# A change to a kernel

A Trainium2 kernel in Tile. Each change is traced through the code before it is run; then its result is given, and at the end why.

## The inputs

From the reference program:

~~~python
kernel_name = 'mk_gnn_resnorm_d1_gnn_r8_304728'
_drawn_inputs = setup_inputs
def setup_inputs(seed: int=0):
    np.random.seed(seed)
    _w = jnp.asarray
    def _rec_inputs():
        import jax
        import jax.numpy as jnp
        _gk = jax.random.key(seed)
        x = -0.000202 + 1 * jax.random.normal(jax.random.fold_in(_gk, 1), (12500, 64), jnp.float32)
        src = jax.random.randint(jax.random.fold_in(_gk, 2), (400000,), 0, 12500, jnp.int32)
        dst = jax.random.randint(jax.random.fold_in(_gk, 3), (400000,), 0, 12500, jnp.int32)
        _o = jnp.argsort(dst, stable=True)
        src = src[_o]
        dst = dst[_o]
        edge_attr_16 = 0.000196303 + 1.00016 * jax.random.normal(jax.random.fold_in(_gk, 11), (400000, 16), jnp.float32)
        return (x, src, dst, edge_attr_16)
    x, src, dst, edge_attr_16 = _rec_inputs()
    def _L0_gnn_setup():
        import jax, jax.numpy as jnp
        import numpy as np
        N_NODES = 12500
        N_EDGES = 200000
        HIDDEN = 64
        EDGE_DIM = 16
        key = jax.random.key(seed)
        ks = jax.random.split(key, 9)
        x = jax.random.normal(ks[0], (N_NODES, HIDDEN), dtype=jnp.float32)
        edge_index = jax.random.randint(ks[1], (2, N_EDGES), 0, N_NODES, dtype=jnp.int32)
        edge_attr = jax.random.normal(ks[2], (N_EDGES, EDGE_DIM), dtype=jnp.float32)
        s1 = 1.0 / np.sqrt(HIDDEN * 2 + EDGE_DIM)
        s2 = 1.0 / np.sqrt(HIDDEN)
        s3 = 1.0 / np.sqrt(HIDDEN * 2)
        W1 = jax.random.uniform(ks[3], (HIDDEN * 2 + EDGE_DIM, HIDDEN), jnp.float32, -s1, s1)
        b1 = jax.random.uniform(ks[4], (HIDDEN,), jnp.float32, -s1, s1)
        W2 = jax.random.uniform(ks[5], (HIDDEN, HIDDEN), jnp.float32, -s2, s2)
        b2 = jax.random.uniform(ks[6], (HIDDEN,), jnp.float32, -s2, s2)
        W3 = jax.random.uniform(ks[7], (HIDDEN * 2, HIDDEN), jnp.float32, -s3, s3)
        b3 = jax.random.uniform(ks[8], (HIDDEN,), jnp.float32, -s3, s3)
        return {'x': x, 'edge_index': edge_index, 'edge_attr': edge_attr, 'W1': W1, 'b1': b1, 'W2': W2, 'b2': b2, 'W3': W3, 'b3': b3}
    _L0_gnn_all = _L0_gnn_setup()
    _L0_gnn_in = {k: v for k, v in _L0_gnn_all.items() if k in ('W1', 'b1', 'W2', 'b2', 'W3', 'b3')}
    del _L0_gnn_all
    return {'x': x, 'src': src, 'dst': dst, 'edge_attr_16': edge_attr_16, 'L0_gnn_W1': _L0_gnn_in['W1'], 'L0_gnn_b1': _L0_gnn_in['b1'], 'L0_gnn_W2': _L0_gnn_in['W2'], 'L0_gnn_b2': _L0_gnn_in['b2'], 'L0_gnn_W3': _L0_gnn_in['W3'], 'L0_gnn_b3': _L0_gnn_in['b3']}
def setup_inputs(seed=0):
    import zlib
    import numpy as np
    out = dict(_drawn_inputs(seed))
    spreads = {}
    factors = {}
    for name, (base, spread) in spreads.items():
        noise = np.random.default_rng([zlib.crc32(name.encode()), seed]).standard_normal(out[name].shape)
        drawn = base * np.exp(spread * noise) if base else spread * noise
        out[name] = jnp.asarray(drawn.astype(out[name].dtype))
    for name, factor in factors.items():
        out[name] = (out[name] * factor).astype(out[name].dtype)
    return out
~~~

## The kernel

This version passes the check below.

~~~python
from contextlib import ExitStack
import concourse.bass as bass
import concourse.tile as tile
from concourse import mybir
from concourse.bass import ds
from concourse.masks import make_identity
from concourse._compat import with_exitstack
F32 = mybir.dt.float32
BF16 = mybir.dt.bfloat16
I32 = mybir.dt.int32
U8 = mybir.dt.uint8
AF = mybir.ActivationFunctionType
OP = mybir.AluOpType
AX = mybir.AxisListType
PSUM = bass.MemoryType.PSUM
DRAM = bass.MemoryType.DRAM
ENG = mybir.EngineType
P = 128
G = 4
CT = 24
OT = 8
S = 48
SCT = 240
AHEAD = 3
RAW = 12
TABLES = 7
ACOLS = (32, 32)
VCOLS = (40, 32)
ROWS = 16
LOADS = 8
XBASE = (0, 64 << 18)
XADDR = 36864
LAG = CT * P // 32
U = 125
NACC = 4
GAHEAD = 2
@with_exitstack
def kernel_body(
    ctx: ExitStack,
    tc: tile.TileContext,
    x: bass.AP,
    xt: bass.AP,
    src_c: bass.AP,
    src_row: bass.AP,
    dst_c: bass.AP,
    dst_row: bass.AP,
    attr_t: bass.AP,
    dst_2: bass.AP,
    attr_2: bass.AP,
    base: bass.AP,
    w1: bass.AP,
    b1: bass.AP,
    w2: bass.AP,
    b2: bass.AP,
    w3: bass.AP,
    b3: bass.AP,
    out: bass.AP,
    edges: int,
):
    nc = tc.nc
    N, D = x.shape
    const = ctx.enter_context(tc.tile_pool(name="const", bufs=1))
    dram = ctx.enter_context(tc.tile_pool(name="dram", bufs=1, space=DRAM))
    pa = dram.tile([N, D], F32, name="pa")
    badi = const.tile([1, 1], I32, name="badi")
    ident = const.tile([P, P], F32, name="ident")
    make_identity(nc, ident)
    with ExitStack() as inner:
        windows(inner, tc, ident, badi, pa, x, xt, src_c, src_row, dst_c, dst_row, attr_t, dst_2, attr_2, base, w1, b1, w2, b2, w3, b3, out, edges)
    flag = nc.values_load(badi[0:1, 0:1], min_val=0, max_val=2 * P,
                          skip_runtime_bounds_check_because="a count of partitions")
    with tc.If(flag > 0):
        general(tc, ident, x, xt, src_c, dst_c, dst_row, attr_t, w1, b1, w2, b2, w3, b3, out, edges)
def windows(ctx, tc, ident, badi, pa, x, xt, src_c, src_row, dst_c, dst_row, attr_t, dst_2, attr_2, base, w1, b1, w2, b2, w3, b3, out, edges):
    nc = tc.nc
    N, D = x.shape
    NP = xt.shape[1]
    A = attr_t.shape[0]
    TILES = edges // P
    NO = base.shape[1]
    assert 2 * (S + A) == P and N + S <= NP
    E = 2 * S
    const = ctx.enter_context(tc.tile_pool(name="fconst", bufs=1))
    fast = ctx.enter_context(tc.tile_pool(name="fast", bufs=1))
    scp = ctx.enter_context(tc.tile_pool(name="scp", bufs=3))
    srcs = {}
    def sources(k, part=None):
        n = min(SCT, TILES - k * SCT)
        if k not in srcs:
            srcs[k] = scp.tile([P, SCT], I32, name="sc")
        p = part or slice(0, n)
        nc.sync.dma_start(srcs[k][:, p], src_c[:, k * SCT + p.start:k * SCT + p.stop])
    sources(0, slice(0, CT))
    bi = fast.tile([1, NO], I32, name="bi")
    nc.sync.dma_start(bi, base)
    w1ab = const.tile([D, 2, D], F32, name="w1ab")
    nc.sync.dma_start(w1ab, w1[0:2 * D, :].rearrange("(s k) m -> k s m", k=D))
    dc = fast.tile([P, TILES], I32, name="dc")
    nc.sync.dma_start(dc[:, :CT], dst_c[:, :CT])
    left = const.tile([1, D], F32, name="left")
    nc.scalar.dma_start(left, b2.rearrange("(o k) -> o k", o=1))
    w1d = const.tile([P, P], F32, name="w1d")
    nc.vector.memset(w1d, 0.0)
    b1s = const.tile([P, 1], F32, name="b1s")
    w2d = const.tile([P, P], F32, name="w2d")
    nc.vector.memset(w2d, 0.0)
    w3s = const.tile([P, D], F32, name="w3s")
    for s in range(2):
        h = slice(s * D, (s + 1) * D)
        nc.scalar.dma_start(w1d[h, h], w1[0:D, :])
        nc.scalar.dma_start(b1s[h, :], b1.rearrange("(k o) -> k o", o=1))
    XC = 2048
    xs = fast.tile([P, NP], F32, name="xs")
    def resident(s, c):
        w = min(XC, NP - c)
        nc.scalar.dma_start(xs[s * D:(s + 1) * D, c:c + w], xt[:, c:c + w])
    resident(0, 0)
    for s in range(2):
        h = slice(s * D, (s + 1) * D)
        nc.scalar.dma_start(w2d[h, h], w2)
    resident(0, XC)
    w3x = const.tile([D, D], F32, name="w3x")
    b3r = const.tile([1, G, D], F32, name="b3r")
    b2p = const.tile([3, D], BF16, name="b2p")
    for s in range(3):
        part = const.tile([1, D], BF16, name=f"part{s}")
        nc.vector.tensor_copy(part, left)
        if s < 2:
            nc.vector.tensor_tensor(left, left, part, op=OP.subtract)
        nc.scalar.dma_start(b2p[s:s + 1, :], part)
    b2r = const.tile([3, OT, D], BF16, name="b2r")
    one3 = const.tile([3, P], BF16, name="one3")
    nc.vector.memset(one3, 1.0)
    ones = const.tile([1, P], F32, name="ones")
    nc.vector.memset(ones, 1.0)
    onec = const.tile([P, 1], F32, name="onec")
    nc.vector.memset(onec, 1.0)
    zero = const.tile([P, 1], F32, name="zero")
    nc.vector.memset(zero, 0.0)
    mis = ctx.enter_context(tc.tile_pool(name="mis", bufs=2, space=PSUM))
    def table(c):
        n = min(8 * P, N - c)
        ps = mis.tile([P, 8, D], F32, name="mm")
        k = (n + P - 1) // P
        for i in range(k):
            o = c + i * P
            nc.tensor.matmul(ps[:, i, :], xs[0:D, o:o + P], w1ab[:, 0, :], start=True, stop=True)
        j = c // (8 * P) % RB
        t = v[:, 2 * j:2 * j + 2].rearrange("p a i d -> p (a i) d")
        nc.scalar.copy(t[:, :k], ps[:, :k])
        f = n // P
        if f:
            nc.scalar.dma_start(pa[c:c + f * P, :].rearrange("(i p) d -> p i d", p=P), t[:, :f])
        if n % P:
            nc.scalar.dma_start(pa[c + f * P:c + n, :], t[:n % P, f, :])
    agg = fast.tile([P, NP], F32, name="agg")
    bf = fast.tile([1, NO], F32, name="bf")
    nc.vector.tensor_copy(bf, bi)
    rowi = fast.tile([P, S], I32, name="rowi")
    nc.gpsimd.iota(rowi, pattern=[[1, S]], base=0, channel_multiplier=0)
    coli = fast.tile([P, 1], I32, name="coli")
    nc.gpsimd.iota(coli, pattern=[[0, 1]], base=0, channel_multiplier=1)
    colf = fast.tile([P, 2], F32, name="colf")
    nc.vector.tensor_copy(colf[:, 0:1], coli)
    nc.vector.tensor_scalar(colf[:, 1:2], colf[:, 0:1], float(S), None, op0=OP.is_ge)
    mask = fast.tile([P, P], F32, name="mask")
    nc.vector.memset(mask[:, :D], 0.0)
    nc.vector.memset(mask[:, D:], 1.0)
    nc.vector.tensor_scalar(mask, mask, colf[:, 1:2], None, op0=OP.is_equal)
    nc.vector.tensor_scalar(colf[:, 1:2], colf[:, 1:2], -float(S), None, op0=OP.mult)
    nc.vector.tensor_tensor(colf[:, 0:1], colf[:, 0:1], colf[:, 1:2], op=OP.add)
    wb = fast.tile([P, NO], F32, name="wb")
    wps = ctx.enter_context(tc.tile_pool(name="wps", bufs=1, space=PSUM))
    wrow = wps.tile([P, 512], F32, name="wrow")
    wn, row = wrow[:, :NO], wrow[:, NO:NO + S]
    nc.vector.tensor_copy(row, rowi)
    pb = mis.tile([P, NO], F32, name="mm")
    nc.tensor.matmul(pb, ones, bf, start=True, stop=True)
    nc.vector.tensor_copy(wb, pb)
    nc.vector.tensor_scalar(wn, pb, colf[:, 0:1], None, op0=OP.add)
    rel = dc.bitcast(F32)
    def relative(a, b):
        f = b // OT * OT
        if f > a:
            nc.vector.tensor_tensor(rel[:, a:f].rearrange("p (c t) -> p c t", t=OT),
                                    dc[:, a:f].rearrange("p (c t) -> p c t", t=OT),
                                    wb[:, a // OT:f // OT, None].to_broadcast([P, (f - a) // OT, OT]), op=OP.subtract)
        if f < b:
            nc.vector.tensor_scalar(rel[:, f:b], dc[:, f:b], wb[:, NO - 1:NO], None, op0=OP.subtract)
    w1bb = fast.tile([D, 2, D], F32, name="w1bb")
    nc.vector.tensor_copy(w1bb, w1ab[:, 1:2, :].to_broadcast([D, 2, D]))
    xw = []
    for k in range(3):
        t = fast.tile([P, P], F32, name=f"xw{k}")
        nc.vector.memset(t, 0.0)
        for q in range(2):
            nc.sync.dma_start(t[E + q * A:E + (q + 1) * A, q * D:(q + 1) * D], w1[2 * D:2 * D + A, :])
        xw.append(t)
    octs = []
    for c in range(-(-TILES // CT)):
        t1 = min(TILES, (c + 1) * CT)
        octs += [(c, t, min(OT, t1 - t), t == c * CT, t + OT >= t1) for t in range(c * CT, t1, OT)]
    with tc.tile_pool(name="gat", bufs=AHEAD + 2) as gat, tc.tile_pool(name="drp", bufs=2) as drp, \
            tc.tile_pool(name="hot", bufs=2) as hot, \
            tc.tile_pool(name="ehp", bufs=5) as ehp, \
            tc.tile_pool(name="work", bufs=2) as work, tc.tile_pool(name="win", bufs=3) as win, \
            tc.tile_pool(name="ps1", bufs=2, space=PSUM) as ps1, \
            tc.tile_pool(name="ps2", bufs=2, space=PSUM) as ps2, \
            tc.tile_pool(name="psa", bufs=1, space=PSUM) as psa, \
            tc.tile_pool(name="cx", bufs=4) as cx, tc.tile_pool(name="cxi", bufs=3) as cxi, \
            tc.tile_pool(name="rx", bufs=2) as rx, tc.tile_pool(name="rxi", bufs=2) as rxi, \
            tc.tile_pool(name="nx", bufs=2) as nx, tc.tile_pool(name="nv", bufs=1) as nv:
        got, loaded, made = {}, {}, {}
        RATE = sum(ACOLS) + sum(VCOLS)
        pairs = []
        while True:
            o = RAW + -(-2 * P * (len(pairs) + 1) // RATE) + 1
            if o >= len(octs) - 1:
                break
            pairs.append(o)
        cols, indices = {}, {}
        xb = xs.bitcast(U8)
        def pieces(o, eng, part):
            if o < RAW:
                return
            lo = (o - RAW) * RATE
            if eng == ENG.Activation:
                lo, n = lo + sum(ACOLS[:part]), ACOLS[part]
            else:
                lo, n = lo + sum(ACOLS) + sum(VCOLS[:part]), VCOLS[part]
            hi = lo + n
            while lo < hi:
                j, e0 = lo // (2 * P), lo % (2 * P)
                if j >= len(pairs):
                    return
                n = min(hi - lo, P - e0 % P, LOADS)
                yield j, e0, n
                lo += n
        ahead = {}
        def addresses(eng, j, e0, n):
            s = e0 // P
            _, regs = nc.values_load_multi_w_load_instructions(
                indices[j][0:1, e0:e0 + n], engines=(eng,), min_val=XBASE[s] + XADDR,
                max_val=XBASE[s] + XADDR + 4 * (N - 1), skip_runtime_bounds_check_because="src names a node")
            return regs
        def columns(o, eng, part):
            batch = list(pieces(o, eng, part))
            coming = batch + list(pieces(o + part, eng, 1 - part))[:1]
            for i, (j, e0, n) in enumerate(batch):
                regs = ahead.pop((eng, j, e0), None) or addresses(eng, j, e0, n)
                if i + 1 < len(coming) and i + 1 < len(batch):
                    ahead[(eng, *coming[i + 1][:2])] = addresses(eng, *coming[i + 1])
                if pairs[j] not in cols:
                    cols[pairs[j]] = cx.tile([P, P], F32, name="cx")
                t = cols[pairs[j]].bitcast(U8)
                s = e0 // P
                h = slice(s * D, (s + 1) * D)
                for e, r in zip(range(e0 % P, e0 % P + n), regs):
                    to, frm = t[h, 4 * e:4 * e + 4], xb[h, ds(r - (XBASE[s] + XADDR), 4)]
                    if eng == ENG.DVE:
                        nc.vector.tensor_reduce(to, frm[:, :, None], AX.X, OP.max)
                    else:
                        nc.scalar.copy(to, frm)
            if len(coming) > len(batch):
                ahead[(eng, *coming[-1][:2])] = addresses(eng, *coming[-1])
        rpairs = []
        while True:
            o = RAW + -(-2 * P * (len(rpairs) + 1) // ROWS) + 1
            if o >= len(octs) - 1:
                break
            rpairs.append(o)
        single, rindex = {}, {}
        pab = pa[:, :].bitcast(U8).rearrange("n d -> (n d)")
        def rows(o):
            lo = (o - RAW) * ROWS
            j, e0 = lo // (2 * P), lo % (2 * P)
            if o < RAW or j >= len(rpairs):
                return
            if e0 == 0:
                single[rpairs[j]] = rx.tile([P, 2, D], F32, name="rx")
            t = single[rpairs[j]].bitcast(U8)
            _, regs = nc.values_load_multi_w_load_instructions(
                rindex[j][0:1, e0:e0 + ROWS], engines=(ENG.SP,), min_val=0, max_val=4 * D * (N - 1),
                skip_runtime_bounds_check_because="src names a node")
            for e, r in zip(range(e0, e0 + ROWS), regs):
                nc.sync.dma_start(t[e % P:e % P + 1, e // P, :], pab[ds(r, 4 * D)].rearrange("(o n) -> o n", o=1))
        def rbegun(o):
            j = (o - RAW) * ROWS // (2 * P)
            return o >= RAW and (o - RAW) * ROWS % (2 * P) == 0 and j < len(rpairs), j
        def rload(o):
            yes, j = rbegun(o)
            if yes:
                rindex[j] = rxi.tile([1, 2 * P], I32, name="rxi")
                e = (octs[rpairs[j]][1] + 2) * P
                nc.sync.dma_start(rindex[j], src_row[:, e:e + 2 * P])
        def raddress(o):
            yes, j = rbegun(o)
            if yes:
                nc.vector.tensor_scalar(rindex[j], rindex[j], 4.0 * D, None, op0=OP.mult)
        def begun(o):
            first, behind = -(-(o - RAW) * RATE // (2 * P)), -(-(o + 1 - RAW) * RATE // (2 * P))
            return range(max(0, first), max(0, min(behind, len(pairs))))
        def index(o):
            for j in begun(o):
                t = cxi.tile([1, 2 * P], I32, name="cxi")
                e = octs[pairs[j]][1] * P
                nc.sync.dma_start(t, src_row[:, e:e + 2 * P])
                indices[j] = t
        def address(o):
            for j in begun(o):
                t = indices[j]
                for s in range(2):
                    h = slice(s * P, (s + 1) * P)
                    nc.vector.tensor_scalar(t[:, h], t[:, h], 4.0, float(XBASE[s] + XADDR), op0=OP.mult, op1=OP.add)
        winrow, winreg = {}, {}
        sums = psa.tile([P, 4, S], F32, name="pg")
        def gather(o):
            c, t0, n, first, last = octs[o]
            ga = gat.tile([P, OT, D], F32, name="ga")
            sc = srcs[t0 // SCT][:, t0 % SCT:]
            if n % 2:
                nc.vector.memset(ga[:, n, :], 0.0)
            for i in range(n):
                if o in (pairs, rpairs)[i // 2 % 2] and i < 4:
                    continue
                nc.gpsimd.indirect_dma_start(
                    out=ga[:, i, :], out_offset=None, in_=x if o < RAW else pa[:, :],
                    in_offset=bass.IndirectOffsetOnAxis(ap=sc[:, i:i + 1], axis=0))
            got[o] = ga
        def bases(eng, o):
            n = min(4, NO - o)
            _, regs = nc.values_load_multi_w_load_instructions(
                bi[0:1, o:o + n], engines=(eng,), min_val=0, max_val=N - 1,
                skip_runtime_bounds_check_because="dst names a node")
            for i in range(n):
                winreg[eng, o + i] = regs[i]
        def window_load(o):
            if o % 4 == 0:
                bases(ENG.SP, o)
            xr = win.tile([D, 2, S], F32, name="xr")
            frm = xt[:, ds(winreg.pop((ENG.SP, o)), S)]
            nc.sync.dma_start(xr, frm[:, None, :].to_broadcast([D, 2, S]))
            winrow[o] = xr
        def window_product(o):
            pw = mis.tile([P, P], F32, name="mm")
            nc.tensor.matmul(pw[:E, :], winrow[o].rearrange("k s w -> k (s w)"), w1bb.rearrange("k s m -> k (s m)"),
                             start=True, stop=True)
            winrow[o] = pw
        def window_copy(o):
            nc.vector.tensor_tensor(xw[o % 3][:E, :], winrow.pop(o)[:E, :], mask[:E, :], op=OP.mult)
        def load(c, o0=0, o1=CT // OT):
            if c not in loaded:
                loaded[c] = (drp.tile([E, CT // 2 * P], I32, name="dr"), hot.tile([P, CT // 2 * P], F32, name="oh"))
            dr, oh = loaded[c]
            e = slice(o0 * OT // 2 * P, o1 * OT // 2 * P)
            d = slice(c * CT // 2 * P + e.start, c * CT // 2 * P + e.stop)
            for k in range(2):
                nc.sync.dma_start(dr[k * S:(k + 1) * S, e], dst_2[k:k + 1, d].to_broadcast([S, e.stop - e.start]))
            nc.sync.dma_start(oh[E:, e], attr_2[:, d])
        hots = {}
        def compare_dst(o):
            c, t0, n, first, last = octs[o]
            n2 = n + n % 2
            dr, oh = loaded[c]
            e = o % 3 * OT // 2 * P
            w = n2 // 2 * P
            oh = oh[:, e:e + w]
            nc.vector.tensor_tensor(oh[:E, :], dr[:, e:e + w], wn[:E, o:o + 1].to_broadcast([E, w]), op=OP.is_equal)
            hots[o] = [oh]
        def compare_nodes(o):
            c, t0, n, first, last = octs[o]
            eh = ehp.tile([P, OT, S], F32, name="eh")
            nc.vector.tensor_tensor(eh[:, :n], row[:, None, :].to_broadcast([P, n, S]),
                                    rel[:, t0:t0 + n, None].to_broadcast([P, n, S]), op=OP.is_equal)
            hots[o].append(eh)
        def first_layer(o):
            c, t0, n, first, last = octs[o]
            n2 = n + n % 2
            k = n2 // 2
            ga = got.pop(o)
            oh, eh = hots.pop(o)
            p1 = ps1.tile([P, OT // 2, P], F32, name="p1")
            nc.tensor.matmul(p1[:, :k], xw[o % 3], oh, start=True, stop=False, skip_group_check=True)
            if o < RAW:
                pt = mis.tile([P, OT // 2, P], F32, name="mm")
                for i in range(k):
                    nc.tensor.matmul(pt[:, i, :], ga[:, 2 * i:2 * i + 2, :].rearrange("p s d -> p (s d)"), ident,
                                     start=True, stop=True)
                xg = work.tile([P, OT // 2, P], F32, name="m")
                nc.vector.tensor_copy(xg[:, :k], pt[:, :k])
                nc.tensor.matmul(p1[:, :k], w1d, xg[:, :k], start=False, stop=True, skip_group_check=True)
            if o in pairs:
                nc.tensor.matmul(p1[:, 0, :], w1d, cols.pop(o), start=False, stop=False, skip_group_check=True)
            for i in range(1 if o in pairs else 0, k if o >= RAW else 0):
                g2 = single.pop(o) if o in rpairs and i == 1 else ga[:, 2 * i:2 * i + 2, :]
                nc.tensor.matmul(p1[:, i, :], g2.rearrange("p s d -> p (s d)"), ident,
                                 start=False, stop=(i == k - 1), skip_group_check=True)
            columns(o, ENG.Activation, 0)
            h = work.tile([P, OT // 2, P], F32, name="h")
            nc.scalar.activation(h[:, :k], p1[:, :k], AF.Silu, bias=b1s)
            made[o] = h, eh
        def second_layer(o):
            c, t0, n, first, last = octs[o]
            n2 = n + n % 2
            k = n2 // 2
            h, eh = made.pop(o)
            p2 = ps2.tile([P, OT, D], F32, name="p2")
            nc.tensor.matmul(p2[:, :n2, :], one3, b2r[:, :n2, :], start=True, stop=False, skip_group_check=True)
            for i in range(k):
                nc.tensor.matmul(p2[:, 2 * i:2 * i + 2, :].rearrange("p s d -> p (s d)"), h[:, i, :], w2d,
                                 start=False, stop=(i == k - 1), skip_group_check=True)
            columns(o + 1, ENG.Activation, 1)
            m = work.tile([P, OT, D], F32, name="m")
            nc.scalar.activation(m[:, :n2], p2[:, :n2], AF.Silu)
            made[o] = m, eh
        def add_up(o):
            c, t0, n, first, last = octs[o]
            m, eh = made.pop(o)
            pg = sums[:, o % 4, :]
            for i in range(n):
                s = i % 2
                nc.tensor.matmul(pg[s * D:(s + 1) * D, :], m[:, i, :], eh[:, i, :],
                                 start=(i < 2), stop=(i >= n - 2), skip_group_check=True)
        def add_window(o):
            a = agg[:, ds(winreg.pop((ENG.DVE, o)), S)]
            nc.vector.tensor_tensor(a, a, sums[:, o % 4, :], op=OP.add)
        groups = [(c, min(G * P, N - c)) for c in range(0, N, G * P)]
        NG = len(groups)
        RB = 6
        v = nv.tile([P, 2 * RB, G, D], F32, name="v")
        mv = nv.tile([P, NG * G, 2], F32, name="mv")
        rstd = nv.tile([P, NG * G], F32, name="rstd")
        eps = nv.tile([P, 1], F32, name="eps")
        LP = 10
        nodes = {}
        def node_load(q):
            c, n = groups[q]
            xa = nx.tile([P, G, D], F32, name="xa")
            nc.sync.dma_start(xa[:n // G], x[c:c + n, :].rearrange("(p i) d -> p i d", i=G))
            nodes[q] = [xa]
        def node_product(q):
            c, n = groups[q]
            p = n // G
            assert p * G == n
            po = mis.tile([P, G, D], F32, name="mm")
            av = agg[:, c:c + n].rearrange("k (p i) -> k i p", i=G)
            xv = xs[0:D, c:c + n].rearrange("k (p i) -> k i p", i=G)
            nc.tensor.matmul(po[:p], ones[:, :p], b3r, start=True, stop=False, skip_group_check=True)
            for i in range(G):
                nc.tensor.matmul(po[:p, i, :], xv[:, i], w3x, start=False, stop=False, skip_group_check=True)
                nc.tensor.matmul(po[:p, i, :], av[:, i], w3s, start=False, stop=(i == G - 1), skip_group_check=True)
            nodes[q].append(po)
        def node_silu(q):
            p = groups[q][1] // G
            z = nx.tile([P, G, D], F32, name="z")
            nc.scalar.activation(z[:p], nodes[q][1][:p], AF.Silu)
            nodes[q].append(z)
        def node_stats(q):
            p = groups[q][1] // G
            xa, po, z = nodes.pop(q)
            vq = v[:p, q % (2 * RB)]
            nc.vector.tensor_add(vq, xa[:p], z[:p])
            st = nx.tile([P, G, 6], F32, name="st")
            for i in range(G):
                nc.vector.bn_stats(st[:p, i, :], vq[:, i, :])
                nc.vector.bn_aggr(mv[:p, q * G + i, :], st[:p, i, :])
        def root(q0, q1):
            nc.scalar.activation(rstd[:, q0 * G:q1 * G], mv[:, q0 * G:q1 * G, 1], AF.Sqrt, bias=eps)
        def inverse(q0, q1):
            nc.vector.reciprocal(rstd[:, q0 * G:q1 * G], rstd[:, q0 * G:q1 * G])
        def divide(q):
            p = groups[q][1] // G
            vq = v[:p, q % (2 * RB)]
            for i in range(G):
                j = q * G + i
                nc.vector.tensor_scalar(vq[:, i, :], vq[:, i, :], mv[:p, j, 0:1], rstd[:p, j:j + 1],
                                        op0=OP.subtract, op1=OP.mult)
        def store(q):
            c, n = groups[q]
            nc.sync.dma_start(out[c:c + n, :].rearrange("(p i) d -> p i d", i=G), v[:n // G, q % (2 * RB)])
        STEP = CT * P * N // edges
        due = [-(-(c + n + LAG) // STEP) for c, n in groups]
        NCH = octs[-1][0] + 1
        lead = {c: o for o, (c, t, n, first, last) in enumerate(octs) if first}
        todo = {}
        def later(o, f, *a):
            todo.setdefault(min(o, NO), []).append((f, a))
        early = sum(d < NCH for d in due)
        batches = [(q, min(q + RB, early - 1)) for q in range(0, early - 1, RB)]
        rest = early - 1
        for q in range(early):
            o = lead[due[q]] + 3 if q < rest else NO
            later(o - 1, node_load, q)
            later(o, node_product, q)
            later(o, node_silu, q)
            later(o + 2, node_stats, q)
        for q0, q1 in batches:
            o = lead[due[q1 - 1]] + 3
            later(o + 3, root, q0, q1)
            later(o + 4, inverse, q0, q1)
            for r in range(q1 - q0):
                later(o + 4 + 2 * r, divide, q0 + r)
                later(o + 5 + 2 * r, store, q0 + r)
        for o in range(min(AHEAD, NO)):
            gather(o)
        window_load(0)
        window_product(0)
        window_copy(0)
        load(0, 0, 1)
        load(0, 1, 3)
        window_load(1)
        window_load(2)
        relative(0, CT)
        lims = nv.tile([P, 2, LP], F32, name="lims")
        tables = list(range(0, N, 8 * P))
        cuts = [SCT] + [min(t + 46 * OT, TILES) for t in range(SCT, TILES, 46 * OT)]
        per = -(-len(tables) // TABLES)
        parts = list(range(0, NP, XC))
        with tc.manual_schedule(engines={ENG.PE, ENG.Activation, ENG.DVE, ENG.SP}):
            compare_dst(0)
            compare_nodes(0)
            for o in range(NO + 1):
                if o == 0:
                    sources(0, slice(CT, SCT))
                    nc.sync.dma_start(dc[:, CT:SCT], dst_c[:, CT:SCT])
                for k in parts[3 * o - 3:3 * o] if o else []:
                    n = min(XC, NP - k)
                    nc.scalar.activation(agg[:, k:k + n], zero.to_broadcast([P, n]), AF.Copy)
                if o < 2:
                    for c in parts[2:5] if o == 0 else parts[5:]:
                        resident(0, c)
                if o == 3:
                    for s in range(2):
                        nc.scalar.dma_start(w3s[s * D:(s + 1) * D, :], w3[D:2 * D, :])
                    nc.scalar.dma_start(w3x, w3[0:D, :])
                    nc.scalar.dma_start(b3r, b3.rearrange("(o i k) -> o i k", o=1, i=1).to_broadcast([1, G, D]))
                if o == 8:
                    nc.scalar.dma_start(dc[:, SCT:], dst_c[:, SCT:])
                if o == RAW:
                    nc.vector.memset(mv, 1.0)
                    nc.vector.memset(eps, 1e-5)
                if 5 <= o < 5 + (len(parts) + 1) // 2:
                    for c in parts[(o - 5) * 2:(o - 4) * 2]:
                        resident(1, c)
                index(o + 3)
                rload(o + 3)
                if o % (SCT // OT) == 6 and (o // (SCT // OT) + 1) * SCT < TILES:
                    sources(o // (SCT // OT) + 1)
                if o + AHEAD < NO:
                    gather(o + AHEAD)
                if o + 2 < NO and octs[o + 2][3] and o + 2:
                    load(octs[o + 2][0])
                if o + 3 < NO:
                    window_load(o + 3)
                if o + 1 < NO:
                    window_product(o + 1)
                if o % 4 == 2:
                    bases(ENG.DVE, o - 2)
                if o >= 4:
                    add_window(o - 4)
                if o + 1 < NO:
                    compare_dst(o + 1)
                columns(o, ENG.DVE, 0)
                if o < NO:
                    first_layer(o)
                if o == 0:
                    nc.vector.tensor_copy(b2r, b2p[:, None, :].to_broadcast([3, OT, D]))
                if o + 1 < NO:
                    window_copy(o + 1)
                    compare_nodes(o + 1)
                columns(o, ENG.DVE, 1)
                if o == 1:
                    relative(CT, SCT)
                if 10 <= o < 9 + len(cuts):
                    relative(cuts[o - 10], cuts[o - 9])
                if 30 <= o < 30 + 2 * LP and o % 2 == 0:
                    k = (o - 30) // 2
                    part = rel[:, k * TILES // LP:(k + 1) * TILES // LP]
                    nc.vector.tensor_reduce(lims[:, 0, k:k + 1], part, AX.X, OP.min)
                    nc.vector.tensor_reduce(lims[:, 1, k:k + 1], part, AX.X, OP.max)
                if o >= 1:
                    for c in tables[(o - 1) * per:o * per]:
                        table(c)
                if o >= 2:
                    add_up(o - 2)
                if o >= 1:
                    second_layer(o - 1)
                address(o + 2)
                raddress(o + 2)
                rows(o)
                if o < NO:
                    for f, a in todo.get(o, []):
                        f(*a)
        evi = xs.bitcast(I32)[:, :3 * NCH]
        nc.gpsimd.iota(evi, pattern=[[STEP, NCH], [0, 3]], base=0, channel_multiplier=0)
        lag = xs[:, 3 * NCH:3 * NCH + NO]
        nc.vector.tensor_tensor(lag, evi[:, :NO], wb, op=OP.subtract)
        lim = nv.tile([P, 3], F32, name="lim")
        nc.vector.tensor_reduce(lim[:, 0:1], lims[:, 0, :], AX.X, OP.min)
        nc.vector.tensor_reduce(lim[:, 1:2], lims[:, 1, :], AX.X, OP.max)
        nc.vector.tensor_reduce(lim[:, 2:3], lag, AX.X, OP.max)
        bad = nv.tile([P, 3], F32, name="bad")
        nc.vector.tensor_scalar(bad[:, 0:1], lim[:, 0:1], 0.0, None, op0=OP.is_lt)
        nc.vector.tensor_scalar(bad[:, 1:2], lim[:, 1:2], float(S - 1), None, op0=OP.is_gt)
        nc.vector.tensor_scalar(bad[:, 2:3], lim[:, 2:3], float(LAG), None, op0=OP.is_gt)
        pc = mis.tile([1, 3], F32, name="mm")
        nc.tensor.matmul(pc, onec, bad, start=True, stop=True)
        bs = nv.tile([1, 1], F32, name="bs")
        nc.vector.tensor_reduce(bs, pc, AX.X, OP.add)
        nc.vector.tensor_copy(badi, bs)
        add_up(NO - 1)
        for o in range(NO - 3, NO):
            add_window(o)
        for f, a in todo.get(NO, []):
            f(*a)
        for q in range(early, NG):
            node_load(q)
            node_product(q)
            node_silu(q)
            node_stats(q)
        root(rest, NG)
        inverse(rest, NG)
        for q in range(rest, NG):
            divide(q)
            store(q)
@with_exitstack
def general(ctx, tc, ident, x, xt, src_c, dst_c, dst_row, attr_t, w1, b1, w2, b2, w3, b3, out, edges):
    nc = tc.nc
    N, D = x.shape
    A = attr_t.shape[0]
    turns = edges // (U * P)
    assert turns * U * P == edges
    ROWS = N + P
    dram = ctx.enter_context(tc.tile_pool(name="gdram", bufs=1, space=DRAM))
    const = ctx.enter_context(tc.tile_pool(name="gconst", bufs=1))
    pa = dram.tile([N, D], F32, name="gpa")
    pb = dram.tile([N, D], F32, name="gpb")
    accs = [dram.tile([ROWS, D], F32, name=f"acc{k}") for k in range(NACC)]
    w1ab = const.tile([D, 2, D], F32, name="gw1ab")
    nc.sync.dma_start(w1ab, w1[0:2 * D, :].rearrange("(s k) m -> k s m", k=D))
    w1c = const.tile([A, D], F32, name="w1c")
    nc.sync.dma_start(w1c, w1[2 * D:2 * D + A, :])
    b1c = const.tile([D, 1], F32, name="b1c")
    nc.sync.dma_start(b1c, b1.rearrange("(k o) -> k o", o=1))
    w2b = const.tile([D + 1, D], F32, name="w2b")
    nc.sync.dma_start(w2b[0:D, :], w2)
    nc.sync.dma_start(w2b[D:D + 1, :], b2.rearrange("(o k) -> o k", o=1))
    w3x = const.tile([D, D], F32, name="gw3x")
    nc.sync.dma_start(w3x, w3[0:D, :])
    w3b = const.tile([D + 1, D], F32, name="w3b")
    nc.sync.dma_start(w3b[0:D, :], w3[D:2 * D, :])
    nc.sync.dma_start(w3b[D:D + 1, :], b3.rearrange("(o k) -> o k", o=1))
    before = const.tile([P, P], F32, name="before")
    col = const.tile([P, P], I32, name="col")
    nc.gpsimd.iota(col, pattern=[[1, P]], base=0, channel_multiplier=-1)
    nc.vector.tensor_scalar(before, col, 0.0, None, op0=OP.is_lt)
    spare = const.tile([P, 1], F32, name="spare")
    sparei = const.tile([P, 1], I32, name="sparei")
    nc.gpsimd.iota(sparei, pattern=[[0, 1]], base=N, channel_multiplier=1)
    nc.vector.tensor_copy(spare, sparei)
    ht = []
    for k in range(3):
        h = const.tile([D + 1, G * P], F32, name=f"ht{k}")
        nc.vector.memset(h[D:D + 1, :], 1.0)
        ht.append(h)
    node_groups = [(c, min(G * P, N - c)) for c in range(0, N, G * P)]
    def tiles(c, n):
        return [(i, min(P, n - i * P)) for i in range((n + P - 1) // P)]
    with tc.tile_pool(name="gpre", bufs=3) as pre, tc.tile_pool(name="zero", bufs=1) as zp, \
            tc.tile_pool(name="gpre_ps", bufs=4, space=PSUM) as pps:
        width = ROWS * D // P
        assert width * P == ROWS * D
        zero = zp.tile([P, width], F32, name="zero")
        nc.gpsimd.memset(zero, 0.0)
        for a in accs:
            nc.scalar.dma_start(bass.AP(tensor=a.tensor, offset=a.offset, ap=[[width, P], [1, width]]), zero)
        for c, n in node_groups:
            xc = pre.tile([D, G * P], F32, name="gxc")
            nc.sync.dma_start(xc[:, :n], xt[:, c:c + n])
            ps = pps.tile([P, G, 2 * D], F32, name="gps")
            t = pre.tile([P, G, 2 * D], F32, name="gt")
            for i, p in tiles(c, n):
                nc.tensor.matmul(ps[:p, i, :], xc[:, i * P:i * P + p], w1ab.rearrange("k s m -> k (s m)"),
                                 start=True, stop=True)
                nc.vector.tensor_copy(t[:p, i], ps[:p, i])
                r = slice(c + i * P, c + i * P + p)
                nc.sync.dma_start(pa[r, :], t[:p, i, :D])
                nc.sync.dma_start(pb[r, :], t[:p, i, D:])
    groups = [(t, min(G, U - t)) for t in range(0, U, G)]
    with tc.tile_pool(name="turn", bufs=1) as turn, tc.tile_pool(name="ggat", bufs=GAHEAD + 2) as gat, \
            tc.tile_pool(name="gwork", bufs=2) as work, tc.tile_pool(name="sums", bufs=3) as sums, \
            tc.tile_pool(name="gps1", bufs=2, space=PSUM) as ps1, \
            tc.tile_pool(name="gps2", bufs=2, space=PSUM) as ps2, \
            tc.tile_pool(name="gps3", bufs=2, space=PSUM) as ps3:
        with tc.For_i(0, turns, 1) as it:
            si = turn.tile([P, U], I32, name="si")
            nc.sync.dma_start(si, src_c[:, ds(it * U, U)])
            di = turn.tile([P, U], I32, name="di")
            nc.sync.dma_start(di, dst_c[:, ds(it * U, U)])
            df = turn.tile([P, U], F32, name="df")
            nc.vector.tensor_copy(df, di)
            off = turn.tile([P, U], F32, name="goff")
            nc.vector.tensor_scalar(off, df, spare, -1.0, op0=OP.subtract, op1=OP.mult)
            got, done = {}, {}
            def gather(g):
                t0, n = groups[g]
                ga = gat.tile([P, G, D], F32, name="gga")
                gb = gat.tile([P, G, D], F32, name="gb")
                for i in range(n):
                    for o, table, ix in ((ga, pa, si), (gb, pb, di)):
                        nc.gpsimd.indirect_dma_start(
                            out=o[:, i, :], out_offset=None, in_=table[:, :],
                            in_offset=bass.IndirectOffsetOnAxis(ap=ix[:, t0 + i:t0 + i + 1], axis=0))
                at = gat.tile([A, G * P], F32, name="at")
                e = it * (U * P) + t0 * P
                nc.sync.dma_start(at[:, :n * P], attr_t[:, ds(e, n * P)])
                dr = gat.tile([P, G * P], I32, name="gdr")
                nc.sync.dma_start(dr[:, :n * P], dst_row[:, ds(e, n * P)].to_broadcast([P, n * P]))
                got[g] = ga, gb, at, dr
            def compute(g):
                t0, n = groups[g]
                ga, gb, at, dr = got.pop(g)
                w = n * P
                same = work.tile([P, G, P], F32, name="same")
                nc.vector.tensor_tensor(same[:, :n], dr.rearrange("p (g e) -> p g e", g=G)[:, :n],
                                        df[:, t0:t0 + n, None].to_broadcast([P, n, P]), op=OP.is_equal)
                earlier = work.tile([P, G, P], F32, name="earlier")
                nc.vector.tensor_tensor(earlier[:, :n], same[:, :n],
                                        before[:, None, :].to_broadcast([P, n, P]), op=OP.mult)
                cnt = work.tile([P, G], F32, name="cnt")
                nc.vector.tensor_reduce(cnt[:, :n], earlier[:, :n], AX.X, OP.add)
                move = work.tile([P, G], F32, name="move")
                nc.vector.scalar_tensor_tensor(move[:, :n], cnt[:, :n], 0.0, off[:, t0:t0 + n],
                                               op0=OP.is_gt, op1=OP.mult)
                ix = sums.tile([P, G], I32, name="ix")
                nc.vector.tensor_tensor(ix[:, :n], move[:, :n], df[:, t0:t0 + n], op=OP.add)
                p1 = ps1.tile([D, G * P], F32, name="gp1")
                nc.tensor.matmul(p1[:, :w], w1c, at[:, :w], start=True, stop=False, skip_group_check=True)
                for i in range(n):
                    c = slice(i * P, (i + 1) * P)
                    nc.tensor.matmul(p1[:, c], ga[:, i, :], ident, start=False, stop=False, skip_group_check=True)
                    nc.tensor.matmul(p1[:, c], gb[:, i, :], ident, start=False, stop=(i == n - 1),
                                     skip_group_check=True)
                h = ht[g % len(ht)]
                nc.scalar.activation(h[0:D, :w], p1[:, :w], AF.Silu, bias=b1c)
                p2 = ps2.tile([P, G, D], F32, name="gp2")
                for i in range(n):
                    nc.tensor.matmul(p2[:, i, :], h[:, i * P:(i + 1) * P], w2b, start=True, stop=True)
                m = work.tile([P, G, D], F32, name="gm")
                nc.scalar.activation(m[:, :n], p2[:, :n], AF.Silu)
                p3 = ps3.tile([P, G, D], F32, name="p3")
                for i in range(n):
                    nc.tensor.matmul(p3[:, i, :], same[:, i, :], m[:, i, :], start=True, stop=True)
                s = sums.tile([P, G, D], F32, name="s")
                nc.scalar.copy(s[:, :n], p3[:, :n])
                done[g] = s, ix
            def scatter(g):
                t0, n = groups[g]
                s, ix = done.pop(g)
                for i in range(n):
                    nc.gpsimd.indirect_dma_start(
                        out=accs[(t0 + i) % NACC][:, :],
                        out_offset=bass.IndirectOffsetOnAxis(ap=ix[:, i:i + 1], axis=0),
                        in_=s[:, i, :], in_offset=None, compute_op=OP.add)
            for g in range(min(GAHEAD, len(groups))):
                gather(g)
            for g in range(len(groups)):
                if g + GAHEAD < len(groups):
                    gather(g + GAHEAD)
                compute(g)
                if g:
                    scatter(g - 1)
            scatter(len(groups) - 1)
    with tc.tile_pool(name="ld", bufs=3) as ld, tc.tile_pool(name="nw", bufs=3) as nw, \
            tc.tile_pool(name="np1", bufs=3, space=PSUM) as np1, \
            tc.tile_pool(name="np2", bufs=3, space=PSUM) as np2:
        NG = len(node_groups)
        v = const.tile([P, NG, G, D], F32, name="gv")
        mv = const.tile([P, NG * G, 2], F32, name="gmv")
        nc.vector.memset(mv, 1.0)
        for k, (c, n) in enumerate(node_groups):
            xc = ld.tile([D, G * P], F32, name="gxn")
            nc.sync.dma_start(xc[:, :n], xt[:, c:c + n])
            pt = np1.tile([D, G * P], F32, name="pt")
            po = np2.tile([P, G, D], F32, name="gpo")
            h = ht[k % len(ht)]
            for i, p in tiles(c, n):
                r = slice(c + i * P, c + i * P + p)
                parts = []
                for q in range(NACC):
                    a = ld.tile([P, D], F32, name=f"a{q}")
                    nc.sync.dma_start(a[:p], accs[q][r, :])
                    parts.append(a)
                for q in range(1, NACC):
                    nc.vector.tensor_add(parts[0][:p], parts[0][:p], parts[q][:p])
                e = slice(i * P, i * P + p)
                nc.tensor.transpose(pt[:, e], parts[0][:p, :], ident[:p, :p])
                nc.scalar.copy(h[0:D, e], pt[:, e])
                nc.tensor.matmul(po[:p, i, :], xc[:, e], w3x, start=True, stop=False)
                nc.tensor.matmul(po[:p, i, :], h[:, e], w3b, start=False, stop=True)
                z = nw.tile([P, D], F32, name="gz")
                nc.scalar.activation(z[:p], po[:p, i], AF.Silu)
                nc.scalar.dma_start(v[:p, k, i, :], x[r, :])
                nc.vector.tensor_add(v[:p, k, i, :], v[:p, k, i, :], z[:p])
                st = nw.tile([P, 6], F32, name="gst")
                nc.vector.bn_stats(st[:p], v[:p, k, i, :])
                nc.vector.bn_aggr(mv[:p, k * G + i, :], st[:p])
        rstd = const.tile([P, NG * G], F32, name="grstd")
        eps = const.tile([P, 1], F32, name="geps")
        nc.vector.memset(eps, 1e-5)
        nc.scalar.activation(rstd, mv[:, :, 1], AF.Sqrt, bias=eps)
        nc.vector.reciprocal(rstd, rstd)
        for k, (c, n) in enumerate(node_groups):
            for i, p in tiles(c, n):
                j = k * G + i
                nc.vector.tensor_scalar(v[:p, k, i, :], v[:p, k, i, :], mv[:p, j, 0:1], rstd[:p, j:j + 1],
                                        op0=OP.subtract, op1=OP.mult)
                nc.sync.dma_start(out[c + i * P:c + i * P + p, :], v[:p, k, i, :])
def kernel(x, src, dst, edge_attr_16, L0_gnn_W1, L0_gnn_b1, L0_gnn_W2, L0_gnn_b2, L0_gnn_W3, L0_gnn_b3):
    import numpy as np
    import concourse.bacc as bacc
    from concourse.bass_utils import run_bass_kernel_spmd
    x = np.ascontiguousarray(x)
    n, d = x.shape
    e, a = edge_attr_16.shape
    tiles = e // P
    assert tiles * P == e
    pad = (tiles % 2) * P
    dst = np.asarray(dst)
    chunks = -(-tiles // CT)
    more = chunks * CT * P - e
    dst_2 = np.concatenate([dst, np.full(more, -1, dst.dtype)]).reshape(-1, 2, P).transpose(1, 0, 2).reshape(2, -1)
    attr_2 = np.concatenate([np.asarray(edge_attr_16), np.zeros((more, a), x.dtype)])
    attr_2 = attr_2.reshape(-1, 2, P, a).transpose(1, 3, 0, 2).reshape(2 * a, -1)
    arrays = {
        "x": x,
        "xt": np.concatenate([x, np.zeros((P, d), x.dtype)]).T,
        "src_c": np.asarray(src).reshape(tiles, P).T,
        "src_row": np.asarray(src)[None],
        "dst_c": dst.reshape(tiles, P).T,
        "dst_row": np.concatenate([dst, np.full(pad, -1, dst.dtype)])[None],
        "attr_t": np.concatenate([np.asarray(edge_attr_16), np.zeros((pad, a), x.dtype)]).T,
        "dst_2": dst_2, "attr_2": attr_2,
        "base": dst[::OT * P][None],
        "w1": L0_gnn_W1, "b1": L0_gnn_b1, "w2": L0_gnn_W2, "b2": L0_gnn_b2, "w3": L0_gnn_W3, "b3": L0_gnn_b3,
    }
    arrays = {f"in_{k}": np.ascontiguousarray(v) for k, v in arrays.items()}
    nc = bacc.Bacc("TRN2", target_bir_lowering=False, num_devices=1)
    args = [nc.dram_tensor(k, v.shape, mybir.dt.from_np(v.dtype), kind="ExternalInput").ap() for k, v in arrays.items()]
    args.append(nc.dram_tensor("out_0", (n, d), F32, kind="ExternalOutput").ap())
    with tile.TileContext(nc) as tc:
        kernel_body(tc, *args, e)
    r = run_bass_kernel_spmd(nc, [arrays], core_ids=[0])
    return r.results[0]["out_0"]
~~~

## The check

Each version is built for the chip and then run in the instruction-level simulator with its race detector on. The run must end, and the outputs must be finite and agree with the reference within bounds. A version can fail by a data race, a semaphore race, a deadlock, NaN or inf, wrong values, a read of memory that it has not written, or a refusal by the build. The simulator fills memory that was never written with NaN and refuses most reads of bytes that still belong to an earlier tile. Tile gives a tile its slot at its first write; tiles of one tag take their slots in the order in which the code first writes them, while other ready work may be reordered; a deadlock over slots is found when the kernel is built.

## Change 1, to the kernel above

~~~diff
--- before.py
+++ after.py
@@ -21,7 +21,7 @@
 OT = 8
 S = 48
 SCT = 240
-AHEAD = 3
+AHEAD = 4
 RAW = 12
 TABLES = 7
 ACOLS = (32, 32)
~~~

### Trace

1. The diff has one hunk: `AHEAD` goes from 3 to 4. It touches three places:
   - `tile_pool(name="gat", bufs=AHEAD + 2)`, tag `ga`, from 5 slots to 6.
   - The prologue `for o in range(min(AHEAD, NO)): gather(o)`.
   - The loop's `if o + AHEAD < NO: gather(o + AHEAD)`.

   Through `gather` it also moves the reads of `srcs`, `x` and `pa`.

2. Sizes: 400000 edges give TILES = 3125. With CT = 24 and OT = 8 there are 130 full chunks of three octs and a last chunk of 5 tiles, so NO = 391. Octs 0, 1, 2 start at tiles 0, 8, 16, and oct 3 starts at tile 24.

3. Does the extra slot fit? One `ga` is 8·64·4 = 2048 bytes per partition.
   - Before the loop pools, `xs` and `agg` take 50512 each and `dc` about 12512. The rest of `fast` brings that pool to about 121056, the constants take about 6400, and `scp` takes 2880. Together that is about 130336.
   - The loop pools: `gat` 12288, `drp` 12288, `hot` 12288, `ehp` 7680, `work` 8192, `win` 1152, `cx` 2048, `cxi` 3072, `rx` 1024, `rxi` 2048, `nx` 4288, `nv` about 13728. Together that is 80096.
   - The total is about 210432. The Trainium skill's SBUF page gives about 208 KiB usable, which is 212992. About 2560 bytes remain, so the slot fits.

4. Do six slots suffice for `ga`? At trip o, `gather(o + 4)` is written before `first_layer(o)` pops oct o. The live octs are o to o+4, five tiles against six slots. No slot cycle arises from this tag.

5. Does the first gather from `pa` now precede its tables? `in_=x if o < RAW else pa[:, :]` picks `pa` from oct 12, issued at trip 8. There are 13 tables of 1024 nodes and `per` = 2. Trip 1 writes tables 0 and 1, trip 6 writes 10 and 11, and trip 7 writes `tables[12:14]`, the last one. Trip 8 comes after, so this read is traced behind all writes of `pa`. It closes with one trip in hand exhausted.

6. Later source blocks: `sources(1)` is traced at trip 6. Oct 30, the first with t0 = 240, is now gathered at trip 26. In the middle, `sources(6)` comes at trip 156 and oct 180 is gathered at trip 176. The last gather, oct 390, is issued at trip 386 and reads block 13, loaded at trip 366. With `scp` at 3 slots, the new lead stays inside the loaded blocks.

7. Does the prologue read only loaded indices? The single load before it is `sources(0, slice(0, CT))`, which fills columns 0 to 23 of `srcs[0]`. The prologue now runs `gather(0)` to `gather(3)`.
   - Oct 0 reads columns 0–7, oct 1 reads 8–15 and oct 2 reads 16–23. All are written.
   - Oct 3 has t0 = 24, so `sc = srcs[0][:, 24:]`. Its eight DMAs take `ap=sc[:, i:i + 1]`, columns 24 to 31.

8. Who writes columns 24 to 31 before that? The writer is `sources(0, slice(CT, SCT))`, under `if o == 0` inside the main loop. The prologue gathers are traced before the loop starts. The tracker orders accesses by trace order, so this load is a later write: it must wait for the gather's read rather than feed it. Nothing else writes that tile: `rowi`, `dc` and the indices of `src_row` are other buffers. The old prologue stopped at oct 2, exactly the 24 preloaded columns, and oct 3 was gathered inside trip 0 after the load.

9. Could a reorder save it? The gathers run on GpSimd, outside the engines of `manual_schedule`. However, the write-after-read edge on columns 24–31 keeps the load behind the gathers. The read of unwritten offsets therefore occurs on every schedule. `srcs[0]` takes its slot with the first partial load, so the slot exists, but these bytes do not yet hold data. `if o in (pairs, rpairs)[...]` skips nothing at oct 3, since pairs begin after RAW.

10. Trip 390 and the tail: `if o + AHEAD < NO` stops gathers at oct 390, which has n = 5 and its pad column cleared by `memset`. No further fault is found there.

11. Space, slots, the `pa` order and the later source blocks all close. The one certain fault is the prologue's `gather(3)`, which reads 8 columns of row indices never written, at the start of the run. Bad node values would follow only from that read. The forecast is a failure by reading unwritten memory, or by the out-of-bounds row addresses those bytes would give, which is the same class.

Verdict before the run: it reads memory that it has not written, or goes out of bounds (chance of passing: 2 in 100).

### Result

The version read memory that it had not written, or went out of bounds.

~~~text
RuntimeError: Attempt to read data for sbuf tensor sc_76 (id: 8) accessed memory that's uninitialized
~~~

## Trying a fix

Step 7 already found it, with step 8 on the order: the message's `sc_76` is `srcs[0]`, allocated as `name="sc"`, and the uninitialized bytes are columns 24 to 31, read by oct 3. The first source load must cover `AHEAD * OT` = 32 columns, and trip 0 the rest.

~~~diff
--- before.py
+++ after.py
@@ -91,5 +91,5 @@
         p = part or slice(0, n)
         nc.sync.dma_start(srcs[k][:, p], src_c[:, k * SCT + p.start:k * SCT + p.stop])
-    sources(0, slice(0, CT))
+    sources(0, slice(0, AHEAD * OT))
     bi = fast.tile([1, NO], I32, name="bi")
     nc.sync.dma_start(bi, base)
@@ -522,5 +522,5 @@
             for o in range(NO + 1):
                 if o == 0:
-                    sources(0, slice(CT, SCT))
+                    sources(0, slice(AHEAD * OT, SCT))
                     nc.sync.dma_start(dc[:, CT:SCT], dst_c[:, CT:SCT])
                 for k in parts[3 * o - 3:3 * o] if o else []:
~~~

The prologue's four gathers read columns 0 to 31, all loaded beforehand, and the second load fills 32 to 239 before trip 0 gathers oct 4. `dc` keeps its own split at `CT`, matching `relative`. No tile grows, and the build had already accepted six `ga` slots. The remaining risk is a hidden fault from gathering oct 12 at trip 8, but the last table is written at trip 7, so passing is very likely. Chance of passing: 93 in 100.

The patched version passed the check.

The run confirms that loading 32 columns before the prologue removes the unwritten read and that no second fault hides behind it in the simulator; the patched version was not run on a chip. The patch cures the fault and keeps the fourth gather of lead and the sixth slot. The first gather now waits for a load of 32 columns instead of 24. No other place needs mending.

## Why change 1 failed

The deciding rule, from the code and the message, is that the index bytes a gather reads must be filled by a write that stands earlier in the code. Before the change, three prologue gathers ended exactly at the preloaded columns. A chip would be harmed too (not run): leftover SBUF bytes would serve as row numbers, giving wrong rows or invalid addresses, which the Trainium skill's page on debugging hangs lists as a cause of aborted DMAs.

The trace in hindsight. Steps 7 and 8 decided it, and both hold. The recount agrees on 3125 tiles, 391 octs, 13 tables with the last written in trip 7 and `pa` first gathered in trip 8, and block 13 loaded at trip 366 before its gather at trip 386. The failing run stopped before it could test the closer `pa` order of step 5; the patched version keeps that order and passed. The space sum of about 210432 bytes is borne out only so far as the builds succeeded.

To carry over. When a prefetch distance grows, multiply the prologue's trip count by the items per trip and compare it with what the partial loads written before the prologue have filled.
